# A change to a kernel

A Trainium2 kernel in Tile for eight cores. Each change is traced through the code before it is run; then its result is given, and at the end why.

## The inputs

From the reference program:

~~~python
kernel_name = 'mk_metaformer_d1_conv_nhwc384_1a5eb8'
_drawn_inputs = setup_float32
def setup_float32(seed: int = 0):
    np.random.seed(seed)
    _w = jnp.asarray
    def _rec_inputs():
        import jax
        import jax.numpy as jnp
        _gk = jax.random.key(0)
        x = -0.0005963 + 1.001 * jax.random.normal(jax.random.fold_in(_gk, 1), (8, 32, 32, 384), jnp.float32)
        return x
    x = _rec_inputs()
    def _L0_conv_setup():
        import jax, jax.numpy as jnp
        import numpy as np
        B, H, W, DIM = (8, 32, 32, 384)
        HEAD_DIM = 32
        NUM_HEADS = DIM // HEAD_DIM
        ATTN_DIM = NUM_HEADS * HEAD_DIM
        GP_NUM = 20
        key = jax.random.key(0)
        k1, k2, k3, k4 = jax.random.split(key, 4)
        x = jax.random.normal(k1, (B, H, W, DIM), dtype=jnp.float32)
        W_qkv = jax.random.normal(k2, (DIM, 3 * ATTN_DIM), dtype=jnp.float32) * DIM ** (-0.5)
        gp_w = jax.random.normal(k3, (GP_NUM, DIM), dtype=jnp.float32) * DIM ** (-0.5)
        t_param = jnp.ones((1,), dtype=jnp.float32)
        W_proj = jax.random.normal(k4, (ATTN_DIM, DIM), dtype=jnp.float32) * ATTN_DIM ** (-0.5)
        return {'x': x, 'W_qkv': W_qkv, 'gp_w': gp_w, 't_param': t_param, 'W_proj': W_proj}
    _L0_conv_all = _L0_conv_setup()
    _L0_conv_in = {k: v for k, v in _L0_conv_all.items() if k in ('W_qkv', 'gp_w', 't_param', 'W_proj', )}
    del _L0_conv_all
    def _L0_ffn_setup():
        import jax, jax.numpy as jnp
        import numpy as np
        D_MODEL = 384
        D_FF = 1536
        key = jax.random.key(0)
        k_x, k1, k2, k3, k4 = jax.random.split(key, 5)
        std = 0.02
        return {'x': jax.random.normal(k_x, (16, 2048, D_MODEL), dtype=jnp.float32), 'c_fc_1': std * jax.random.normal(k1, (1536, 32), dtype=jnp.float32), 'c_fc_2': std * jax.random.normal(k2, (1, 12), dtype=jnp.float32), 'c_proj_1': std * jax.random.normal(k3, (32, 1536), dtype=jnp.float32), 'c_proj_2': std * jax.random.normal(k4, (12, 1), dtype=jnp.float32)}
    _L0_ffn_all = _L0_ffn_setup()
    _L0_ffn_in = {k: v for k, v in _L0_ffn_all.items() if k in ('c_fc_1', 'c_fc_2', 'c_proj_1', 'c_proj_2', )}
    del _L0_ffn_all
    return {
        "x": x,
        "L0_conv_W_qkv": _L0_conv_in["W_qkv"],
        "L0_conv_gp_w": _L0_conv_in["gp_w"],
        "L0_conv_t_param": _L0_conv_in["t_param"],
        "L0_conv_W_proj": _L0_conv_in["W_proj"],
        "L0_ffn_c_fc_1": _L0_ffn_in["c_fc_1"],
        "L0_ffn_c_fc_2": _L0_ffn_in["c_fc_2"],
        "L0_ffn_c_proj_1": _L0_ffn_in["c_proj_1"],
        "L0_ffn_c_proj_2": _L0_ffn_in["c_proj_2"],
    }
def setup_float32(seed=0):
    import zlib
    import numpy as np
    out = dict(_drawn_inputs(seed))
    spreads = {}
    factors = {'L0_conv_gp_w': 8.0,
     'L0_ffn_c_fc_1': 8.0,
     'L0_ffn_c_fc_2': 8.0,
     'L0_ffn_c_proj_1': 8.0,
     'L0_ffn_c_proj_2': 8.0}
    for name, (base, spread) in spreads.items():
        noise = np.random.default_rng([zlib.crc32(name.encode()), seed]).standard_normal(out[name].shape)
        drawn = base * np.exp(spread * noise) if base else spread * noise
        out[name] = jnp.asarray(drawn.astype(out[name].dtype))
    for name, factor in factors.items():
        out[name] = (out[name] * factor).astype(out[name].dtype)
    return out
def setup_inputs():
    return {k: jnp.asarray(v).astype(jnp.bfloat16) for k, v in setup_float32(0).items()}
~~~

## The kernel

This version passes the check below.

~~~python
from concourse import bass, mybir
from concourse.masks import make_identity
from concourse.replica_groups import get_cc_xor_peer_info
BF = mybir.dt.bfloat16
F32 = mybir.dt.float32
AF = mybir.ActivationFunctionType
ALU = mybir.AluOpType
AX = mybir.AxisListType
NH = 12
NT = 8
GP = 20
SCALE = 32.0 ** -0.5
LEAD0 = 12
LEAD = 16
RAMP = (1, 9, 17, 25)
EARLY = 8
SEQ = [0, 2, 1, 3, 4, 6, 5, 7, 8, 10, 9, 11]
NDUP = 5
NWARM = 20
NKEEP = 128
PERM = [0, 2, 4, 6, 1, 3, 5, 7]
CHUNKS = [[0], [1], [2, 3], [4, 5], [6, 7]]
def input_shard_spec():
    return {"x": (("core_a", "core_b", "hbm"), None, None, None)}
def kernel(tc, ins, outs):
    nc = tc.nc
    x = ins["x"]
    out = outs[0]
    with tc.sbuf_pool(name="sb", bufs=1) as sb, tc.psum_pool(name="ps", bufs=2) as ps, \
            tc.sbuf_pool(name="wk", bufs=2) as wk:
        epool_cm = tc.sbuf_pool(name="ep", bufs=1)
        ep = epool_cm.__enter__()
        def pst(tag, dt=F32):
            n = 1024 if tag == "g" else 512
            return ps.tile([128, n if dt == F32 else 2 * n], dt, name="ps_" + tag, tag=tag,
                           bufs={"s": 3, "g": 2, "z": 1}[tag])
        xsb = sb.tile([128, NT, 416], BF, name="xsb")
        xv = x[0].rearrange("h w c -> (h w) c").rearrange("(t p) c -> p t c", p=128)
        tp = sb.tile([128, 1], BF, name="tp")
        wx = sb.tile([128, 3, 1184], BF, name="wx")
        gpin = sb.tile([GP, NH, 32], BF, name="gpin")
        wpx = sb.tile([128, 4, 416], BF, name="wpx")
        wpn = sb.tile([128, 3, 416], BF, name="wpn")
        f1 = sb.tile([128, 12, 32], BF, name="f1")
        p1 = sb.tile([32, 1536], BF, name="p1")
        c2 = sb.tile([32, 12], BF, name="c2")
        c2p = sb.tile([128, 12], BF, name="c2p")
        ms = tc.manual_schedule()
        ms.__enter__()
        nc.sync.dma_start(out=xsb[:, 0:2, 0:384], in_=xv[:, 0:2, :])
        nc.scalar.dma_start(out=xsb[:, 2:4, 0:384], in_=xv[:, 2:4, :])
        nc.sync.dma_start(out=xsb[:, 4:6, 0:384], in_=xv[:, 4:6, :])
        nc.scalar.dma_start(out=xsb[:, 6:8, 0:384], in_=xv[:, 6:8, :])
        nc.gpsimd.dma_start(out=tp[:], in_=ins["L0_conv_t_param"][:].unsqueeze(0).broadcast_to([128, 1]))
        nc.scalar.dma_start(out=gpin[:], in_=ins["L0_conv_gp_w"][:, :].flatten().rearrange("(h g d) -> g h d", h=NH, g=GP))
        nc.scalar.dma_start(out=c2[:], in_=ins["L0_ffn_c_fc_2"][:, :].broadcast_to([32, 12]))
        nc.sync.dma_start(out=wx[:, :, 0:1152], in_=ins["L0_conv_W_qkv"].rearrange("(k p) c -> p k c", p=128))
        nc.sync.dma_start(out=c2p[:], in_=ins["L0_ffn_c_proj_2"].rearrange("e o -> o e").broadcast_to([128, 12]))
        nc.sync.dma_start(out=wpn[:, :, 0:384], in_=ins["L0_conv_W_proj"].rearrange("(k p) c -> p k c", p=128))
        def late_loads():
            for q in range(4):
                nc.sync.dma_start(out=wpx[32 * q:32 * q + 32, :, 0:384],
                                  in_=ins["L0_conv_W_proj"][256:384, :].rearrange("(h d) c -> d h c", d=32))
            nc.sync.dma_start(out=f1[:], in_=ins["L0_ffn_c_fc_1"].rearrange("(i p) j -> p i j", p=128))
            nc.sync.dma_start(out=p1[:], in_=ins["L0_ffn_c_proj_1"][:, :])
        ident = sb.tile([128, 128], BF, name="ident")
        make_identity(nc, ident[:])
        mhalf = sb.tile([128, 4], F32, name="mhalf")
        nc.gpsimd.memset(mhalf[:], -0.5)
        mone = sb.tile([128, 4], F32, name="mone")
        nc.gpsimd.memset(mone[:], -1.0)
        ones = sb.tile([128, 32], BF, name="ones")
        nc.vector.memset(ones[:], 1.0)
        bd = sb.tile([128, 3, 4, GP], BF, name="bd")
        nc.vector.memset(bd[:], 0.0)
        gwt = sb.tile([128, NT, NH, 32], BF, name="gwt")
        nc.gpsimd.memset(gwt[:, :, :, GP:32], 0.0)
        gwzt = ep.tile([128, 2, 2, NT, 64], BF, name="gwzt")
        nc.vector.memset(gwzt[:], 0.0)
        epst = sb.tile([128, 1], F32, name="epst")
        nc.vector.memset(epst[:], 1e-6)
        tf = sb.tile([128, 4], F32, name="tf")
        rt = sb.tile([128, 1], F32, name="rt")
        dummy = sb.tile([128, 1], F32, name="dummy")
        nc.scalar.activation(tf[:, 0:1], tp[:], AF.Abs)
        nc.scalar.activation(tf[:, 1:2], tf[:, 0:1], AF.Exp, scale=-1.0)
        nc.scalar.activation(tf[:, 1:2], tf[:, 1:2], AF.Ln, bias=1.0)
        nc.scalar.activation(tf[:, 2:3], tp[:], AF.Relu)
        wz = ep.tile([128, 512], BF, name="wz")
        nc.vector.memset(wz[:], 0.0)
        pw = pst("g")
        def warm(n):
            for i in range(n):
                nc.tensor.matmul(pw[:, 0:512], lhsT=wz[:, 0:128], rhs=wz[:], start=True, stop=True)
        warm(NWARM)
        def warm_z(n):
            p = pst("z")
            for i in range(n):
                nc.tensor.matmul(p[:], lhsT=wz[:, 0:128], rhs=wz[:], start=True, stop=True)
        K1 = sb.tile([32, 32, 12], BF, name="K1")
        K2 = sb.tile([128, 32, 12], BF, name="K2")
        cs = sb.tile([32, 1], F32, name="cs")
        BDP = {}
        def make_bd(part):
            if part == 0:
                pg = BDP["p"] = pst("z", BF)
                for Q in range(3):
                    nc.tensor.transpose(pg[:, Q * 32:Q * 32 + GP],
                                        gpin[:, 4 * Q:4 * Q + 4, :].rearrange("g h d -> g (h d)"), ident[0:GP, 0:GP])
                return
            pg = BDP["p"]
            for j in range(4):
                r = slice(32 * j, 32 * j + 32)
                nc.vector.tensor_copy(bd[r, :, j, :], pg[r, 0:96].rearrange("p (q g) -> p q g", q=3)[:, :, 0:GP])
        def make_k():
            nc.vector.reduce_sum(cs[:], c2[:], axis=AX.X)
            nc.vector.tensor_scalar(cs[:], cs[:], 1.0 / 384.0, None, ALU.mult)
            nc.vector.tensor_scalar(K1[:], K1[:], cs[:], None, ALU.subtract)
        def make_m():
            pm = pst("z", BF)
            for kc in range(3):
                nc.tensor.transpose(pm[:, kc * 32:kc * 32 + 32],
                                    K1[:].rearrange("p j e -> p (j e)")[:, kc * 128:kc * 128 + 128], ident[0:32, 0:32])
            nc.vector.tensor_copy(wx[:, :, 1152:1184], pm[:, 0:96].rearrange("p (k j) -> p k j", k=3))
        mv = sb.tile([128, NT, 2], F32, name="mv")
        rstd = sb.tile([128, NT], F32, name="rstd")
        std = sb.tile([128, NT], F32, name="std")
        xh = sb.tile([128, NT, 384], BF, name="xh")
        xT = sb.tile([128, 3, 1024], BF, name="xT")
        pT = [pst("s", BF) for _ in range(3)]
        def l_stats(t):
            st = wk.tile([128, 6], F32, name="st", bufs=8)
            nc.vector.bn_stats(st[:], xsb[:, t, 0:384])
            return st
        def l_norm(t):
            nc.vector.tensor_scalar(xh[:, t, :], xsb[:, t, 0:384], mv[:, t, 0:1], rstd[:, t:t + 1], ALU.subtract, ALU.mult)
            for kc in range(3):
                nc.tensor.transpose(pT[kc][:, t * 128:(t + 1) * 128], xh[:, t, kc * 128:(kc + 1) * 128], ident[:])
        def l_rstd(a):
            nc.gpsimd.tensor_scalar(rstd[:, a], mv[:, a, 1], 1e-6, None, ALU.add)
            nc.gpsimd.tensor_tensor(rstd[:, a], rstd[:, a], mhalf[:, 0:4], ALU.pow)
        make_bd(0)
        sts = [l_stats(t) for t in range(4)]
        for t in range(4):
            nc.vector.bn_aggr(mv[:, t, :], sts[t][:])
        l_rstd(slice(0, 4))
        sts = [l_stats(t) for t in range(4, 8)]
        for t in range(4):
            nc.vector.bn_aggr(mv[:, 4 + t, :], sts[t][:])
        l_rstd(slice(4, 8))
        nc.gpsimd.affine_select(out=K1[:], in_=c2[:].unsqueeze(1).to_broadcast([32, 32, 12]), pattern=[[-1, 32], [0, 12]],
                                compare_op=ALU.is_equal, fill=0.0, base=0, channel_multiplier=1)
        for t in range(4):
            l_norm(t)
        make_bd(1)
        for t in range(4, 8):
            l_norm(t)
        warm(5)
        nc.scalar.activation(dummy[:], tf[:, 2:3], AF.Exp, scale=-1.0)
        nc.vector.tensor_copy(xT[:, 0, :], pT[0][:])
        nc.scalar.copy(xT[:, 1, :], pT[1][:])
        nc.vector.tensor_copy(xT[:, 2, :], pT[2][:])
        qkT = sb.tile([128, 3328], F32, name="qkT", tag="big", bufs=1)
        qkv_ = qkT[:].bitcast(BF)[:, 0:6144].rearrange("p (q w n) -> p q w n", q=3, w=2)
        qkR = ep.tile([128, 3, 2, 1024], BF, name="qkR")
        def rot_qk(Q):
            for a, b in ((0, 64), (64, 0)):
                nc.sync.dma_start(out=qkR[a:a + 64, Q, :, :], in_=qkv_[b:b + 64, Q, :, :])
        def qk_half(Q, w, half, tag, eng, p=None, po=0):
            if p is None:
                p = pst(tag)
            for kc in range(3):
                nc.tensor.matmul(p[:, po:po + 512], lhsT=wx[:, kc, w * 384 + Q * 128:w * 384 + Q * 128 + 128],
                                 rhs=xT[:, kc, half * 512:half * 512 + 512], start=(kc == 0), stop=(kc == 2))
            d = qkv_[:, Q, w, half * 512:half * 512 + 512]
            if eng == "a":
                nc.scalar.copy(d, p[:, po:po + 512])
            elif eng == "v":
                nc.vector.tensor_copy(d, p[:, po:po + 512])
        def qk_chunk(Q, w, c8):
            p = pst("s")
            for kc in range(3):
                nc.tensor.matmul(p[:, 0:128], lhsT=wx[:, kc, w * 384 + Q * 128:w * 384 + Q * 128 + 128],
                                 rhs=xT[:, kc, c8 * 128:c8 * 128 + 128], start=(kc == 0), stop=(kc == 2))
            nc.scalar.copy(qkv_[:, Q, w, c8 * 128:c8 * 128 + 128], p[:, 0:128])
        E = {}
        Z = {}
        GT = {}
        GZ = {}
        D = {}
        PVP = {}
        VV = {}
        nrm = sb.tile([128, 2, NH * NT], F32, name="nrm")
        rz = nrm[:, 0, :].rearrange("p (h t) -> p h t", h=NH)
        gwT = sb.tile([128, 3, 1024], BF, name="gwT")
        gwR = ep.tile([128, 3, 1024], BF, name="gwR")
        vsb = sb.tile([128, NT, 384], BF, name="vsb")
        outT = sb.tile([128, NH, 256], BF, name="outT")
        def s_half(h, mt, half):
            Q, j = divmod(SEQ[h], 4)
            src = qkv_
            if half == 0:
                E[h, mt] = ep.tile([128, 1024], BF, name="E", tag="E", bufs=29)
            elif h > 0 or mt >= NDUP:
                j = (j + 2) % 4
                src = qkR
            r = slice(32 * j, 32 * j + 32)
            p = pst("s")
            nc.tensor.matmul(p[:], lhsT=src[r, Q, 1, mt * 128:mt * 128 + 128],
                             rhs=src[r, Q, 0, half * 512:half * 512 + 512], start=True, stop=True)
            nc.scalar.activation(E[h, mt][:, half * 512:half * 512 + 512], p[:], AF.Exp, scale=SCALE)
        ZP = {}
        def zp_bank(w):
            if w not in ZP:
                ZP[w] = pst("z")
            return ZP[w]
        FRESH = {}
        def fresh(w):
            f = FRESH.setdefault(w, True)
            FRESH[w] = False
            return f
        def keep_warm(w, n):
            st = FRESH.get(w, True)
            nc.tensor.matmul(zp_bank(w)[:, 0:n], lhsT=wz[:, 0:128], rhs=wz[:, 0:n], start=st, stop=True,
                             skip_group_check=True)
        def z_part(h, mt):
            z = zp_bank(h - 2)
            st = fresh(h - 2)
            for nt in range(NT):
                nc.tensor.matmul(z[:, 256 + nt * 32:288 + nt * 32], lhsT=E[h, mt][:, nt * 128:nt * 128 + 128], rhs=ones[:],
                                 start=(st and nt == 0), stop=(mt == NT - 1), skip_group_check=True)
        def gz_buf(h):
            return gwzt[:, SEQ[h] % 2, (h // 4 * 2 + h % 2) % 2]
        def z_rec(h):
            nc.vector.reciprocal(rz[:, h, :], zp_bank(h - 2)[:, 256:512].rearrange("p (t c) -> p t c", c=32)[:, :, 0])
            o = 32 * (SEQ[h] % 2)
            nc.gpsimd.tensor_tensor(gz_buf(h)[:, :, o:o + GP], gwt[:, :, SEQ[h], 0:GP],
                                    rz[:, h, :].unsqueeze(2).to_broadcast([128, NT, GP]), ALU.mult)
        def z_tr(h, eng="a"):
            p = pst("s", BF)
            hi = SEQ[h] % 4 // 2
            for u in range(4):
                for half in range(2):
                    r = 64 * ((hi + half) % 2)
                    nc.tensor.transpose(p[r:r + 64, u * 128:u * 128 + 128], gz_buf(h)[:, 4 * half + u, :], ident[:],
                                        tile_position=(0, r))
            GT[h] = ep.tile([128, 512], BF, name="gzT", bufs=2)
            if eng == "a":
                nc.scalar.copy(GT[h][:], p[:, 0:512])
            else:
                nc.vector.tensor_copy(GT[h][:], p[:, 0:512])
        def g_half(h, mt, half):
            Q, j = divmod(SEQ[h], 4)
            src = gwT
            if half == 0:
                GZ[h, mt] = pst("g")
            else:
                j = (j + 2) % 4
                src = gwR
            r = slice(32 * j, 32 * j + 32)
            nc.tensor.matmul(GZ[h, mt][:, half * 512:half * 512 + 512], lhsT=src[r, Q, mt * 128:mt * 128 + 128],
                             rhs=GT[h][r, :], start=True, stop=True)
        def ttr(h, mt):
            if mt == 0:
                D[h] = wk.tile([128, NT], F32, name="D", bufs=3)
            e = E[h, mt]
            nc.vector.tensor_tensor_reduce(out=e[:], in0=GZ[h, mt][:], in1=e[:], scale=1.0, scalar=1e-8, op0=ALU.mult,
                                           op1=ALU.add, accum_out=D[h][:, mt:mt + 1])
        def vprep(h, a, b):
            rd = wk.tile([128, NT], F32, name="rd", bufs=3)
            n = b - a
            nc.gpsimd.tensor_tensor(rd[:, 0:n], D[h][:, a:b], mone[:, 0:n], ALU.pow)
            vv = wk.tile([128, 4, 32], BF, name="vv", bufs=3)
            nc.gpsimd.tensor_tensor(vv[:, 0:n, :], vsb[:, a:b, 32 * SEQ[h]:32 * SEQ[h] + 32],
                                    rd[:, 0:n].unsqueeze(2).to_broadcast([128, n, 32]), ALU.mult)
            for m in range(a, b):
                VV[h, m] = vv[:, m - a, :]
        def pv(h, mt):
            z = zp_bank(h)
            st = fresh(h)
            for q in range(4):
                nc.tensor.matmul(z[32 * q:32 * q + 32, 0:256], lhsT=VV[h, mt],
                                 rhs=E[h, mt][:, q * 256:q * 256 + 256], start=st, stop=(mt == NT - 1),
                                 tile_position=(0, 32 * q), skip_group_check=True)
        def pv_evac(h):
            nc.scalar.copy(outT[:, SEQ[h], :], zp_bank(h)[:, 0:256])
        LGE = {}
        def lg_part(Q, half, p=None, po=0, part=3):
            if p is None:
                p = pst("s")
            for u in range(4 if part & 1 else 0):
                t = 4 * half + u
                nc.tensor.matmul(p[:, po + u * 80:po + u * 80 + 80], lhsT=qkv_[:, Q, 0, t * 128:t * 128 + 128],
                                 rhs=bd[:, Q, :, :].rearrange("p j g -> p (j g)"), start=True, stop=True,
                                 skip_group_check=True)
            if not part & 2:
                return
            lg = wk.tile([128, 16, GP], BF, name="lge")
            nc.scalar.activation(lg[:].rearrange("p a g -> p (a g)"), p[:, po:po + 320], AF.Exp, scale=rt[:])
            LGE[Q, half] = lg
        gsum = nrm[:, 1, :].rearrange("p (q f a) -> p q f a", q=3, f=2)
        def lg_norm(Q, half):
            lg = LGE[Q, half]
            s = gsum[:, Q, half, :]
            nc.vector.reduce_sum(s, lg[:], axis=AX.X)
            nc.vector.reciprocal(s, s)
            nc.gpsimd.tensor_tensor(gwt[:, 4 * half:4 * half + 4, 4 * Q:4 * Q + 4, 0:GP],
                                    lg[:].rearrange("p (t j) g -> p t j g", t=4),
                                    s.rearrange("p (t j) -> p t j", t=4).unsqueeze(3).to_broadcast([128, 4, 4, GP]), ALU.mult)
        def lg_tr(Q, eng):
            p = pst("s", BF)
            for t in range(NT):
                nc.tensor.transpose(p[:, t * 128:t * 128 + 128],
                                    gwt[:, t, 4 * Q:4 * Q + 4, :].rearrange("p j g -> p (j g)"), ident[:])
            if eng == "a":
                nc.scalar.copy(gwT[:, Q, :], p[:])
            else:
                nc.vector.tensor_copy(gwT[:, Q, :], p[:])
            for a, b in ((0, 64), (64, 0)):
                nc.sync.dma_start(out=gwR[a:a + 64, Q, :], in_=gwT[b:b + 64, Q, :])
        nc.vector.tensor_tensor(tf[:, 1:2], tf[:, 1:2], tf[:, 2:3], ALU.add)
        nc.vector.reciprocal(rt[:], tf[:, 1:2])
        nc.vector.scalar_tensor_tensor(std[:], mv[:, :, 1], 1e-6, rstd[:], ALU.add, ALU.mult)
        make_k()
        pq = pst("g")
        pk = pst("g")
        qk_half(0, 0, 0, None, "a", pq, 0)
        qk_half(0, 1, 0, None, "v", pk, 0)
        qk_half(0, 0, 1, None, "a", pq, 512)
        qk_half(0, 1, 1, None, "v", pk, 512)
        rot_qk(0)
        late_loads()
        make_m()
        warm_z(3)
        FV = {}
        def f_v(t):
            u = t % 2
            if u == 0:
                FV["p"] = pst("g")
            p = FV["p"]
            for kc in range(3):
                nc.tensor.matmul(p[:, u * 512:u * 512 + 416], lhsT=xT[:, kc, t * 128:t * 128 + 128],
                                 rhs=wx[:, kc, 768:1184], start=(kc == 0), stop=(kc == 2))
            if u == 1:
                pv3 = p[:].rearrange("p (u c) -> p u c", u=2)
                nc.vector.tensor_copy(vsb[:, t - 1:t + 1, :], pv3[:, :, 0:384])
                for v in range(2):
                    nc.vector.tensor_scalar(xsb[:, t - 1 + v, 384:416], pv3[:, v, 384:416], std[:, t - 1 + v:t + v], None,
                                            ALU.mult)
        def f_lg():
            p = pst("g")
            for part in (1, 2):
                for half in range(2):
                    lg_part(0, half, p, 512 * half, part)
        def f_qk(Q, w, half):
            if half == 0:
                FV["qk"] = pst("g")
            p = FV["qk"]
            qk_half(Q, w, half, None, None, p, 512 * half)
            if half == 1:
                nc.vector.tensor_copy(qkv_[:, Q, w, :], p[:])
        fill = {0: [(f_v, 0)], 1: [(f_v, 1)], 2: [(f_lg,)], 3: [(f_v, 2), (lg_norm, 0, 0)], 4: [(f_v, 3), (lg_norm, 0, 1)],
                5: [(f_qk, 1, 0, 0)], 6: [(f_qk, 1, 0, 1), (lg_tr, 0, "v")], 7: [(f_v, 4)], 8: [(f_v, 5)],
                9: [(z_rec, 0), (f_qk, 1, 1, 0)], 10: [(z_tr, 0, "v"), (f_qk, 1, 1, 1), (rot_qk, 1), (f_v, 6)], 11: [(f_v, 7)]}
        for e in range(LEAD0):
            s_half(*divmod(e, NT), 0)
            s_half(*divmod(e, NT), 1)
            if e >= 2 and e - 2 < NT:
                z_part(0, e - 2)
            for f, *ar in fill.get(e, []):
                f(*ar)
        f1T = sb.tile([64, 6, 128], BF, name="f1T")
        p1T = sb.tile([128, 12, 32], BF, name="p1T")
        WPT = wk.tile([128, 3, 384], BF, name="wpT", bufs=1)
        def x_f1():
            p = pst("s", BF)
            for k in range(6):
                nc.tensor.transpose(p[0:64, k * 128:k * 128 + 128], f1[:, 2 * k:2 * k + 2, :].rearrange("p i j -> p (i j)"),
                                    ident[:])
            nc.scalar.copy(f1T[:].rearrange("p k i -> p (k i)"), p[0:64, 0:768])
        def x_p1():
            p = pst("s", BF)
            for i in range(12):
                nc.tensor.transpose(p[:, i * 32:i * 32 + 32], p1[:, i * 128:i * 128 + 128], ident[0:32, 0:32])
            nc.scalar.copy(p1T[:].rearrange("p i j -> p (i j)"), p[:, 0:384])
        def x_wpt(kc):
            p = pst("s", BF)
            for Q in range(3):
                nc.tensor.transpose(p[:, Q * 128:Q * 128 + 128], wpn[:, Q, kc * 128:kc * 128 + 128], ident[:])
            nc.scalar.copy(WPT[:, kc, :], p[:, 0:384])
        def x_wpm():
            p = pst("s")
            for Q in range(2):
                for kc in range(3):
                    nc.tensor.matmul(p[:, Q * 32:Q * 32 + 32], lhsT=WPT[:, kc, 128 * Q:128 * Q + 128], rhs=wx[:, kc, 1152:1184],
                                     start=(Q == 0 and kc == 0), stop=(kc == 2), skip_group_check=True)
            for h in range(4):
                for kc in range(3):
                    for q in range(4):
                        nc.tensor.matmul(p[32 * q:32 * q + 32, 64 + h * 32:96 + h * 32],
                                         lhsT=WPT[:, kc, 256 + 32 * h:288 + 32 * h], rhs=wx[:, kc, 1152:1184],
                                         start=False, stop=(kc == 2), tile_position=(0, 32 * q), skip_group_check=True)
            nc.scalar.copy(wpn[:, 0:2, 384:416], p[:, 0:64].rearrange("p (h j) -> p h j", h=2))
            nc.scalar.copy(wpx[:, :, 384:416], p[:, 64:192].rearrange("p (h j) -> p h j", h=4))
        def x_k2():
            for r in range(4):
                rr = slice(32 * r, 32 * r + 32)
                nc.gpsimd.affine_select(out=K2[rr], in_=c2p[rr].unsqueeze(1).to_broadcast([32, 32, 12]),
                                        pattern=[[-1, 32], [0, 12]], compare_op=ALU.is_equal, fill=0.0, base=0,
                                        channel_multiplier=1)
        t32 = {}
        def x_gelu_table():
            nc.scalar.activation(dummy[:], tf[:, 2:3], AF.Gelu)
        outN = sb.tile([128, 2, 4, 256], BF, name="outN")
        PA = {}
        def x_nat(h):
            Q, j = divmod(SEQ[h], 4)
            for q in range(4):
                nc.sync.dma_start(out=outN[32 * j:32 * j + 32, Q, q, :], in_=outT[32 * q:32 * q + 32, SEQ[h], :])
        def x_proj(t):
            if not t32:
                t32["t"] = sb.tile([128, 3328], F32, name="t32", tag="big", bufs=1)
            p = pst("s")
            for Q in range(2):
                nc.tensor.matmul(p[:, 0:416], lhsT=outN[:, Q, t // 2, (t % 2) * 128:(t % 2) * 128 + 128],
                                 rhs=wpn[:, Q, :], start=(Q == 0), stop=False, skip_group_check=True)
            nc.tensor.matmul(p[:, 0:416], lhsT=ident[:], rhs=xsb[:, t, :], start=False, stop=True, skip_group_check=True)
            nc.scalar.copy(t32["t"][:, t * 416:t * 416 + 416], p[:, 0:416])
        okb = sb.tile([128, 2, 2 * NH * NT], BF, name="okb")
        fsum = sb.tile([1, 1], F32, name="fsum")
        flag = sb.tile([1, 1], mybir.dt.int32, name="flag")
        COND = {}
        def x_range():
            n = nrm[:].rearrange("p a b -> p (a b)")
            nc.gpsimd.tensor_scalar(okb[:, 0, :], n, 2.0 ** -60, None, ALU.is_ge)
            nc.gpsimd.tensor_scalar(okb[:, 1, :], n, 2.0 ** 60, None, ALU.is_le)
            nc.gpsimd.tensor_tensor(okb[:, 0, :], okb[:, 0, :], okb[:, 1, :], ALU.mult)
        def x_flag():
            p = pst("s")
            nc.tensor.matmul(p[0:1, 0:2 * NH * NT], lhsT=ones[:, 0:1], rhs=okb[:, 0, :], start=True, stop=True)
            nc.vector.reduce_sum(fsum[:], p[0:1, 0:2 * NH * NT], axis=AX.X)
            nc.vector.tensor_scalar(flag[:], fsum[:], 128.0 * 2 * NH * NT - 0.5, None, ALU.is_lt)
        def x_cond():
            COND["v"] = nc.values_load(flag[0:1, 0:1],
                                       skip_runtime_bounds_check_because="only a branch condition, never an address")
        extras = {}
        def add(s, f, *a):
            extras.setdefault(s, []).append((f, a))
        for w in range(2):
            for c8 in range(8):
                add(24 + 8 * w + c8, qk_chunk, 2, w, c8)
        add(17, lg_part, 1, 0)
        add(19, lg_part, 1, 1)
        add(20, lg_norm, 1, 0)
        add(21, lg_norm, 1, 1)
        add(24, lg_tr, 1, "v")
        add(39, rot_qk, 2)
        add(41, lg_part, 2, 0)
        add(43, lg_part, 2, 1)
        add(44, lg_norm, 2, 0)
        add(45, lg_norm, 2, 1)
        add(49, lg_tr, 2, "v")
        add(47, x_k2)
        add(52, x_f1)
        add(54, x_p1)
        add(57, x_wpt, 0)
        add(59, x_wpt, 1)
        add(61, x_wpt, 2)
        add(65, x_wpm)
        add(84, x_gelu_table)
        for k in range(4):
            add(88 + 2 * k, x_proj, PERM[k])
        add(86, x_range)
        add(88, x_flag)
        add(91, x_cond)
        NS = NH * NT
        emitted = LEAD0
        hdone = 2 * LEAD0
        zdone = NT - 1
        later = {}
        pvq = {}
        win = {"w": -1, "open": 0, "z": [(1, m) for m in range(NT) if 8 + m > zdone], "p": []}
        def at(s, f, *a):
            later.setdefault(s, []).append((f, a))
        def run(fl):
            for f, a in fl:
                f(*a)
        def window(s, mid):
            w = win["w"]
            if w >= NH or s < win["open"]:
                run(mid)
                return
            zav = [u for u in win["z"] if 8 * u[0] + u[1] <= emitted - 2 or emitted == NS]
            pav = [u for u in win["p"] if pvq.get(u, 1000) <= s]
            rem = len(win["z"]) + len(win["p"])
            left = max(1, 8 * w + 10 - s + 1)
            n = max(2, -(-rem // left)) if w < NH - 1 else 4
            if w < 0:
                n = 3
            first, second = (zav, pav) if len(win["z"]) >= len(win["p"]) else (pav, zav)
            if len(first) < 2 <= len(second):
                first, second = second, first
            take = (first + second)[:n]
            for u in [u for u in take if u in zav]:
                z_part(*u)
                win["z"].remove(u)
            run(mid)
            if take:
                keep_warm(w, NKEEP)
            for u in [u for u in take if u in pav]:
                pv(*u)
                win["p"].remove(u)
            if not win["z"] and not win["p"]:
                if w >= 0:
                    pv_evac(w)
                    if w < 8:
                        at(s + 1, x_nat, w)
                if w + 2 < NH:
                    at(s + 1, z_rec, w + 2)
                    at(s + 2, z_tr, w + 2)
                win["w"] = w = w + 1
                win["open"] = s + 2 if w < NH - 1 else s + 1
                win["z"] = [(w + 2, m) for m in range(NT)] if w + 2 < NH else []
                win["p"] = [(w, m) for m in range(NT)] if w < NH else []
        if True:
            for s in range(NS + 6):
                if s >= NS and win["w"] >= NH:
                    break
                want = min(2 * NS, 2 * (LEAD0 + s + 1) + sum(s >= r for r in RAMP))
                es = list(range(hdone, want))
                hdone = max(hdone, want)
                emitted = hdone // 2
                ev = later.pop(s, [])
                if s < NS:
                    h, mt = divmod(s, NT)
                    for half in range(2):
                        g_half(h, mt, half)
                for e in es:
                    s_half(*divmod(e // 2, NT), e % 2)
                run([x for x in ev if x[0] is z_rec])
                run([x for x in ev if x[0] is z_tr])
                if s < NS:
                    ttr(h, mt)
                    if mt % 2 == 1:
                        vprep(h, mt - 1, mt + 1)
                        for m in (mt - 1, mt):
                            pvq[h, m] = s + (3 if s < NS - 3 else 2)
                window(s, [x for x in ev if x[0] not in (z_rec, z_tr)] + extras.pop(s, []))
        assert not later and not extras, (later, extras)
        epool_cm.__exit__(None, None, None)
        tl = tc.sbuf_pool(name="tl", bufs=1)
        tl_ = tl.__enter__()
        def slow_head(sp, h, oner, gws, gp0):
            r = slice(0, 32)
            r1 = slice(0, 1)
            wst = sp.tile([128, 3, 2, 32], BF, name="wst")
            for w in range(2):
                nc.sync.dma_start(out=wst[:, :, w, :], in_=wx[:, :, bass.ds(h * 32 + w * 384, 32)])
            vst = sp.tile([128, NT, 32], BF, name="vst")
            nc.sync.dma_start(out=vst[:], in_=vsb[:, :, bass.ds(h * 32, 32)])
            gph = sp.tile([32, GP], BF, name="gph")
            nc.sync.dma_start(out=gph[:], in_=gp0[:, bass.ds(h * GP, GP)])
            sqk = sp.tile([32, 2, 1024], BF, name="sqk")
            for w in range(2):
                for half in range(2):
                    p = pst("s")
                    for kc in range(3):
                        nc.tensor.matmul(p[0:32, :], lhsT=wst[:, kc, w, :], rhs=xT[:, kc, half * 512:half * 512 + 512],
                                         start=(kc == 0), stop=(kc == 2))
                    nc.scalar.copy(sqk[:, w, half * 512:half * 512 + 512], p[0:32, :])
            mx = sp.tile([128, NT], F32, name="mx")
            mxb = sp.tile([128, NT], BF, name="mxb")
            for t in range(NT):
                p = pst("g")
                for half in range(2):
                    nc.tensor.matmul(p[:, half * 512:half * 512 + 512], lhsT=sqk[r, 0, t * 128:t * 128 + 128],
                                     rhs=sqk[r, 1, half * 512:half * 512 + 512], start=True, stop=True)
                nc.vector.reduce_max(mx[:, t:t + 1], p[:], axis=AX.X)
            nc.vector.tensor_scalar(mxb[:], mx[:], -1.0, None, ALU.mult)
            p = pst("s", BF)
            for t in range(NT):
                nc.tensor.transpose(p[0:1, t * 128:t * 128 + 128], mxb[:, t:t + 1], ident[:])
            row = sp.tile([1, 1024], BF, name="row")
            nc.scalar.copy(row[:], p[0:1, :])
            e = sp.tile([128, NT, 1024], BF, name="es")
            for mt in range(NT):
                for half in range(2):
                    hs = slice(half * 512, half * 512 + 512)
                    p = pst("s")
                    nc.tensor.matmul(p[:], lhsT=sqk[r, 1, mt * 128:mt * 128 + 128], rhs=sqk[r, 0, hs], start=True, stop=False)
                    nc.tensor.matmul(p[:], lhsT=oner[r1, :], rhs=row[r1, hs], start=False, stop=True)
                    nc.scalar.activation(e[:, mt, hs], p[:], AF.Exp, scale=SCALE)
            z = pst("z")
            for mt in range(NT):
                for nt in range(NT):
                    nc.tensor.matmul(z[:, nt * 32:nt * 32 + 32], lhsT=e[:, mt, nt * 128:nt * 128 + 128], rhs=ones[:],
                                     start=(mt == 0 and nt == 0), stop=(mt == NT - 1), skip_group_check=True)
            rzs = sp.tile([128, NT], F32, name="rzs")
            nc.vector.reciprocal(rzs[:], z[:, 0:256].rearrange("p (t c) -> p t c", c=32)[:, :, 0])
            p = pst("s")
            for t in range(NT):
                nc.tensor.matmul(p[:, t * GP:t * GP + GP], lhsT=sqk[:, 0, t * 128:t * 128 + 128], rhs=gph[:],
                                 start=(t == 0), stop=True, skip_group_check=True)
            pg = p[:, 0:NT * GP].rearrange("p (t g) -> p t g", t=NT)
            mg = sp.tile([128, 2, NT], F32, name="mg")
            lgs = sp.tile([128, NT, GP], F32, name="lgs")
            nc.vector.reduce_max(mg[:, 0, :], pg, axis=AX.X)
            nc.vector.tensor_tensor(lgs[:], pg, mg[:, 0, :].unsqueeze(2).to_broadcast([128, NT, GP]), ALU.subtract)
            nc.scalar.activation(lgs[:], lgs[:], AF.Exp, scale=rt[:])
            nc.vector.reduce_sum(mg[:, 1, :], lgs[:], axis=AX.X)
            nc.vector.reciprocal(mg[:, 1, :], mg[:, 1, :])
            nc.vector.tensor_tensor(gws[:, 0, :, 0:GP], lgs[:], mg[:, 1, :].unsqueeze(2).to_broadcast([128, NT, GP]), ALU.mult)
            nc.vector.tensor_tensor(gws[:, 1, :, 0:GP], gws[:, 0, :, 0:GP], rzs[:].unsqueeze(2).to_broadcast([128, NT, GP]),
                                    ALU.mult)
            gT = sp.tile([32, 2, 1024], BF, name="gT")
            for w in range(2):
                p = pst("s", BF)
                for t in range(NT):
                    nc.tensor.transpose(p[0:32, t * 128:t * 128 + 128], gws[:, w, t, :], ident[:])
                nc.scalar.copy(gT[:, w, :], p[0:32, :])
            d = sp.tile([128, 2, NT], F32, name="ds")
            for mt in range(NT):
                p = pst("g")
                for half in range(2):
                    nc.tensor.matmul(p[:, half * 512:half * 512 + 512], lhsT=gT[:, 0, mt * 128:mt * 128 + 128],
                                     rhs=gT[:, 1, half * 512:half * 512 + 512], start=True, stop=True)
                nc.vector.tensor_tensor_reduce(out=e[:, mt, :], in0=p[:], in1=e[:, mt, :], scale=1.0, scalar=1e-8,
                                               op0=ALU.mult, op1=ALU.add, accum_out=d[:, 0, mt:mt + 1])
            nc.vector.reciprocal(d[:, 1, :], d[:, 0, :])
            vs = sp.tile([128, NT, 32], BF, name="vs")
            nc.vector.tensor_tensor(vs[:], vst[:], d[:, 1, :].unsqueeze(2).to_broadcast([128, NT, 32]),
                                    ALU.mult)
            z = pst("z")
            for mt in range(NT):
                for q in range(4):
                    nc.tensor.matmul(z[32 * q:32 * q + 32, 0:256], lhsT=vs[:, mt, :], rhs=e[:, mt, q * 256:q * 256 + 256],
                                     start=(mt == 0), stop=(mt == NT - 1), tile_position=(0, 32 * q), skip_group_check=True)
            nc.scalar.copy(outT[:, bass.ds(h, 1), :].rearrange("p a n -> p (a n)"), z[:, 0:256])
        with tc.If(COND["v"] != 0):
            with tc.sbuf_pool(name="slow", bufs=1) as sp:
                oner = sp.tile([1, 128], BF, name="oner")
                nc.vector.memset(oner[:], 1.0)
                gws = sp.tile([128, 2, NT, 32], BF, name="gws")
                nc.vector.memset(gws[:], 0.0)
                gp0 = sp.tile([32, NH * GP], BF, name="gp0")
                for j in range(4):
                    nc.sync.dma_start(out=gp0[:].rearrange("p (q j g) -> p q j g", q=3, j=4)[:, :, j, :],
                                      in_=bd[32 * j:32 * j + 32, :, j, :])
                with tc.For_i(0, NH, 1) as h:
                    slow_head(sp, h, oner, gws, gp0)
                for h in range(8):
                    x_nat(h)
                for k in range(4):
                    x_proj(PERM[k])
                x_gelu_table()
        tt = t32["t"]
        mv2 = sb.tile([128, NT, 2], F32, name="mv2")
        rs2 = sb.tile([128, NT], F32, name="rs2")
        yb = sb.tile([128, NT, 2, 32], BF, name="yb")
        yT = sb.tile([64, 1024], BF, name="yT")
        zT = sb.tile([128, 1024], BF, name="zT")
        osb = xh
        outg = tl_.tile([128, 8, NT, 384], BF, name="outg")
        PP = {}
        def t_proj(ks, banks):
            if ks[0] >= 4:
                for k, bk in zip(ks, banks):
                    t = PERM[k]
                    nc.tensor.matmul(bk, lhsT=ident[:], rhs=xsb[:, t, :], start=True, stop=False, skip_group_check=True)
                    for Q in range(2):
                        nc.tensor.matmul(bk, lhsT=outN[:, Q, t // 2, (t % 2) * 128:(t % 2) * 128 + 128],
                                         rhs=wpn[:, Q, :], start=False, stop=False, skip_group_check=True)
            for h in range(EARLY, NH):
                for k, bk in zip(ks, banks):
                    t = PERM[k]
                    q = t // 2
                    nc.tensor.matmul(bk, lhsT=outT[32 * q:32 * q + 32, SEQ[h], (t % 2) * 128:(t % 2) * 128 + 128],
                                     rhs=wpx[32 * q:32 * q + 32, SEQ[h] - 8, :], start=(h == EARLY and ks[0] < 4),
                                     stop=(h == NH - 1), skip_group_check=True)
            for k, bk in zip(ks, banks):
                PP[k] = bk
        def tvw(k):
            t = PERM[k]
            return tt[:, t * 416:t * 416 + 416]
        def t_add(k):
            if k < 4:
                nc.vector.tensor_tensor(tvw(k), PP[k], tvw(k), ALU.add)
            else:
                nc.scalar.copy(tvw(k), PP[k])
        def t_bn(k):
            st = wk.tile([128, 6], F32, name="st", bufs=8)
            nc.vector.bn_stats(st[:], tvw(k)[:, 0:384])
            nc.vector.bn_aggr(mv2[:, k, :], st[:])
        def t_stat(ks):
            for k in ks:
                t_bn(k)
            a = slice(ks[0], ks[-1] + 1)
            nc.gpsimd.tensor_scalar(rs2[:, a], mv2[:, a, 1], 1e-5, None, ALU.add)
            nc.gpsimd.tensor_tensor(rs2[:, a], rs2[:, a], mhalf[:, 0:len(ks)], ALU.pow)
        I32 = mybir.dt.int32
        nw = sb.tile([128, 3, NT], F32, name="nw")
        def t_rsqrt(a, b):
            v, hv, t, y = nw[:, 0, a:b], nw[:, 1, a:b], nw[:, 2, a:b], rs2[:, a:b]
            nc.vector.tensor_scalar(v, mv2[:, a:b, 1], 1e-5, None, ALU.add)
            nc.vector.tensor_scalar(hv, v, -0.5, None, ALU.mult)
            nc.vector.tensor_scalar(y.bitcast(I32), v.bitcast(I32), 1, None, ALU.logical_shift_right)
            nc.vector.tensor_scalar(y.bitcast(I32), y.bitcast(I32), -1, 0x5F3759DF, ALU.mult, ALU.add)
            for _ in range(3):
                nc.vector.tensor_tensor(t, y, y, ALU.mult)
                nc.vector.tensor_tensor(t, t, hv, ALU.mult)
                nc.vector.scalar_tensor_tensor(y, t, 1.5, y, ALU.add, ALU.mult)
        def t_y(ks):
            py = pst("s", BF)
            n = len(ks) * 128
            for i, k in enumerate(ks):
                nc.vector.tensor_scalar(yb[:, k, :, :], tvw(k)[:, 384:416].unsqueeze(1).to_broadcast([128, 2, 32]),
                                        rs2[:, k:k + 1], None, ALU.mult)
                nc.tensor.transpose(py[0:64, i * 128:i * 128 + 128], yb[:, k, :, :].rearrange("p r j -> p (r j)"), ident[:])
            nc.vector.tensor_copy(yT[:, ks[0] * 128:ks[0] * 128 + n], py[0:64, 0:n])
        FP = {}
        def f_first(ks, u):
            n = len(ks) * 128
            cc_ = slice(ks[0] * 128, ks[0] * 128 + n)
            nb = 3 if len(ks) == 1 else 2
            p = pst("g")
            for b in range(nb):
                for r in range(2):
                    nc.tensor.matmul(p[:, r * 512 + b * n:r * 512 + b * n + n],
                                     lhsT=f1T[32 * r:32 * r + 32, nb * u + b, :], rhs=yT[32 * r:32 * r + 32, cc_],
                                     start=True, stop=True, skip_group_check=True)
            hT = wk.tile([128, 2, 512], BF, name="hT", bufs=3)
            nc.scalar.activation(hT[:, :, 0:nb * n], p[:].rearrange("p (r x) -> p r x", r=2)[:, :, 0:nb * n], AF.Gelu)
            FP[ks[0], u] = hT
        def f_second(ks, u):
            n = len(ks) * 128
            nb = 3 if len(ks) == 1 else 2
            hT = FP.pop((ks[0], u))
            if u == 0:
                FP[ks[0]] = pst("s")
            pz = FP[ks[0]]
            for b in range(nb):
                for r in range(2):
                    cnt = 2 * (nb * u + b) + r
                    w = cnt % 4
                    nc.tensor.matmul(pz[32 * w:32 * w + 32, 0:n], lhsT=p1T[:, cnt, :],
                                     rhs=hT[:, r, b * n:b * n + n], start=(cnt < 4), stop=(cnt >= 8),
                                     tile_position=(0, 32 * w), skip_group_check=True)
        def f_out(ks):
            n = len(ks) * 128
            nc.vector.tensor_copy(zT[:, ks[0] * 128:ks[0] * 128 + n], FP[ks[0]][:, 0:n])
            for k in ks:
                po = pst("z" if k % 2 else "s")
                nc.tensor.matmul(po[:, 0:384], lhsT=zT[:, k * 128:k * 128 + 128], rhs=K2[:].rearrange("p j e -> p (j e)"),
                                 start=True, stop=True)
                nc.vector.tensor_tensor(osb[:, k, :], po[:, 0:384], tvw(k)[:, 0:384], ALU.add)
        C0, C1, C2, C3, C4 = CHUNKS
        pa, pb = pst("g"), pst("g")
        t_proj((0, 1, 2, 3), [pa[:, 0:416], pa[:, 512:928], pb[:, 0:416], pb[:, 512:928]])
        t_proj((4, 5), [pst("s")[:, 0:416], pst("s")[:, 0:416]])
        t_add(0)
        t_stat([0])
        t_add(1)
        t_stat([1])
        t_add(4)
        t_add(5)
        t_y(C0)
        t_add(2)
        f_first(C0, 0)
        t_add(3)
        f_first(C0, 1)
        t_y(C1)
        t_bn(2)
        t_bn(3)
        f_second(C0, 0)
        f_first(C1, 0)
        f_second(C0, 1)
        f_out(C0)
        t_rsqrt(2, 4)
        f_first(C1, 1)
        f_second(C1, 0)
        t_y(C2)
        f_second(C1, 1)
        f_out(C1)
        f_first(C2, 0)
        f_first(C2, 1)
        t_bn(4)
        t_bn(5)
        t_proj((6,), [pst("s")[:, 0:416]])
        f_second(C2, 0)
        f_first(C2, 2)
        t_rsqrt(4, 6)
        t_y(C3)
        t_add(6)
        t_proj((7,), [pst("z")[:, 0:416]])
        t_add(7)
        f_second(C2, 1)
        f_first(C3, 0)
        f_second(C2, 2)
        f_out(C2)
        t_bn(6)
        t_bn(7)
        f_first(C3, 1)
        f_second(C3, 0)
        t_rsqrt(6, 8)
        f_first(C3, 2)
        f_second(C3, 1)
        t_y(C4)
        f_first(C4, 0)
        f_second(C3, 2)
        f_out(C3)
        f_first(C4, 1)
        f_second(C4, 0)
        f_first(C4, 2)
        f_second(C4, 1)
        f_second(C4, 2)
        f_out(C4)
        ms.__exit__(None, None, None)
        ov = out.rearrange("b h w c -> b (h w) c").rearrange("b (q two p) c -> b p two q c", p=128, two=2)
        with tc.collective(replica_groups=[list(range(8))], shared_outs=[outg[:]], sems=NT) as cc:
            for arm in tc.SwitchCoreId([mybir.EngineType.Pool, mybir.EngineType.SP]):
                rank = arm.logical % 8
                if rank == 0:
                    cc.wait_entry_barrier(synchronizes=[])
                    for k in range(NT):
                        inc = 0
                        for r in range(1, 8):
                            me = get_cc_xor_peer_info(arm.logical ^ r, r, node_id_4=arm.node_id_4)
                            inc += bin(me.peer_dma_mask).count("1")
                        for ko in ([0, 1] if k == 0 else [k + 1] if k < NT - 1 else []):
                            nc.sync.dma_start(out=ov[0, :, ko // 4, ko % 4, :], in_=osb[:, ko, :])
                        cc.wait_inc(cc.sems[k], inc, acquire=[outg[:, r, k, :] for r in range(1, 8)])
                        nc.sync.dma_start(out=ov[1:8, :, k // 4, k % 4, :].rearrange("b p c -> p b c"), in_=outg[:, 1:8, k, :])
                else:
                    peer = get_cc_xor_peer_info(arm.logical, rank, node_id_4=arm.node_id_4)
                    for k in range(NT):
                        cc.remote_dma(outg[:, rank, k, :], osb[:, k, :], remote_sem=cc.sems[k], pid=peer.peer_pid,
                                      routing_id=peer.peer_routing_id, dma_engine_mask=peer.peer_dma_mask)
        tl.__exit__(None, None, None)
~~~

## The check

Each version is built for the chip and then run in the instruction-level simulator with its race detector on. The run must end, and the outputs must be finite and agree with the reference within bounds. A version can fail by a data race, a semaphore race, a deadlock, NaN or inf, wrong values, a read of memory that it has not written, or a refusal by the build. The simulator fills memory that was never written with NaN and refuses most reads of bytes that still belong to an earlier tile. Tile gives a tile its slot at its first write; tiles of one tag take their slots in the order in which the code first writes them, while other ready work may be reordered; a deadlock over slots is found when the kernel is built. The race detector takes semaphore waits and drains, with what follows from them, as order. Queue order serves between TensorE's matmuls and transposes, except in the row-tile case below; on another engine it does not order a compute instruction's write after an earlier compute instruction's read, whatever the distance. It also counts as data races, when nothing orders them, two engines on one PSUM bank and 32-partition quadrant, reads included; two matmuls from different row tiles of one tiling mode into one bank and quadrant; and two Pool instructions in which different Q7 cores both read or both write the same 16 partitions, the cores being counted from each operand's start partition. A wait on an engine's compute instruction covers its earlier compute instructions. Most reads of SBUF or PSUM bytes last written under another tensor's name are refused, padding included.

## Change 1, to the kernel above

~~~diff
--- before.py
+++ after.py
@@ -662,15 +662,15 @@
         osb = xh
         outg = tl_.tile([128, 8, NT, 384], BF, name="outg")
         PP = {}
-        def t_proj(ks, banks):
-            if ks[0] >= 4:
+        def t_proj(ks, banks, part=3):
+            if ks[0] >= 4 and part & 1:
                 for k, bk in zip(ks, banks):
                     t = PERM[k]
                     nc.tensor.matmul(bk, lhsT=ident[:], rhs=xsb[:, t, :], start=True, stop=False, skip_group_check=True)
                     for Q in range(2):
                         nc.tensor.matmul(bk, lhsT=outN[:, Q, t // 2, (t % 2) * 128:(t % 2) * 128 + 128],
                                          rhs=wpn[:, Q, :], start=False, stop=False, skip_group_check=True)
-            for h in range(EARLY, NH):
+            for h in range(EARLY, NH) if part & 2 else ():
                 for k, bk in zip(ks, banks):
                     t = PERM[k]
                     q = t // 2
@@ -709,14 +709,16 @@
                 nc.vector.tensor_tensor(t, y, y, ALU.mult)
                 nc.vector.tensor_tensor(t, t, hv, ALU.mult)
                 nc.vector.scalar_tensor_tensor(y, t, 1.5, y, ALU.add, ALU.mult)
-        def t_y(ks):
-            py = pst("s", BF)
-            n = len(ks) * 128
+        PY = {}
+        def t_ya(ks):
+            py = PY[ks[0]] = pst("s", BF)
             for i, k in enumerate(ks):
                 nc.vector.tensor_scalar(yb[:, k, :, :], tvw(k)[:, 384:416].unsqueeze(1).to_broadcast([128, 2, 32]),
                                         rs2[:, k:k + 1], None, ALU.mult)
                 nc.tensor.transpose(py[0:64, i * 128:i * 128 + 128], yb[:, k, :, :].rearrange("p r j -> p (r j)"), ident[:])
-            nc.vector.tensor_copy(yT[:, ks[0] * 128:ks[0] * 128 + n], py[0:64, 0:n])
+        def t_yb(ks):
+            n = len(ks) * 128
+            nc.vector.tensor_copy(yT[:, ks[0] * 128:ks[0] * 128 + n], PY[ks[0]][0:64, 0:n])
         FP = {}
         def f_first(ks, u):
             n = len(ks) * 128
@@ -745,11 +747,11 @@
                     nc.tensor.matmul(pz[32 * w:32 * w + 32, 0:n], lhsT=p1T[:, cnt, :],
                                      rhs=hT[:, r, b * n:b * n + n], start=(cnt < 4), stop=(cnt >= 8),
                                      tile_position=(0, 32 * w), skip_group_check=True)
-        def f_out(ks):
+        def f_out(ks, tag=None):
             n = len(ks) * 128
             nc.vector.tensor_copy(zT[:, ks[0] * 128:ks[0] * 128 + n], FP[ks[0]][:, 0:n])
             for k in ks:
-                po = pst("z" if k % 2 else "s")
+                po = pst(tag or ("z" if k % 2 else "s"))
                 nc.tensor.matmul(po[:, 0:384], lhsT=zT[:, k * 128:k * 128 + 128], rhs=K2[:].rearrange("p j e -> p (j e)"),
                                  start=True, stop=True)
                 nc.vector.tensor_tensor(osb[:, k, :], po[:, 0:384], tvw(k)[:, 0:384], ALU.add)
@@ -763,48 +765,53 @@
         t_stat([1])
         t_add(4)
         t_add(5)
-        t_y(C0)
+        t_ya(C0)
         t_add(2)
+        t_yb(C0)
         f_first(C0, 0)
+        t_stat([2])
+        t_ya(C1)
         t_add(3)
         f_first(C0, 1)
-        t_y(C1)
-        t_bn(2)
-        t_bn(3)
+        t_yb(C1)
+        t_stat([3])
         f_second(C0, 0)
         f_first(C1, 0)
         f_second(C0, 1)
+        t_bn(4)
         f_out(C0)
-        t_rsqrt(2, 4)
         f_first(C1, 1)
+        b67 = [pst("z")[:, 0:416], pst("z")[:, 0:416]]
+        t_proj((6, 7), b67, 1)
+        t_ya(C2)
+        t_yb(C2)
+        t_bn(5)
+        f_first(C2, 0)
         f_second(C1, 0)
-        t_y(C2)
         f_second(C1, 1)
-        f_out(C1)
-        f_first(C2, 0)
+        t_proj((6, 7), b67, 2)
+        t_rsqrt(4, 6)
+        f_out(C1, "s")
+        t_add(6)
+        t_add(7)
+        t_ya(C3)
         f_first(C2, 1)
-        t_bn(4)
-        t_bn(5)
-        t_proj((6,), [pst("s")[:, 0:416]])
+        t_yb(C3)
         f_second(C2, 0)
+        t_bn(6)
+        t_bn(7)
         f_first(C2, 2)
-        t_rsqrt(4, 6)
-        t_y(C3)
-        t_add(6)
-        t_proj((7,), [pst("z")[:, 0:416]])
-        t_add(7)
         f_second(C2, 1)
         f_first(C3, 0)
         f_second(C2, 2)
         f_out(C2)
-        t_bn(6)
-        t_bn(7)
+        t_rsqrt(6, 8)
         f_first(C3, 1)
         f_second(C3, 0)
-        t_rsqrt(6, 8)
+        t_ya(C4)
+        t_yb(C4)
         f_first(C3, 2)
         f_second(C3, 1)
-        t_y(C4)
         f_first(C4, 0)
         f_second(C3, 2)
         f_out(C3)
~~~

### Trace

Step 1, the hunks.
- `t_proj(ks, banks, part=3)`: bit 1 gates the opening matmuls (`ident`, `outN`/`wpn`), bit 2 gates the heads loop over `outT`/`wpx`. `PP[k] = bk` still runs on each call.
- `t_y` is split into `t_ya` (tag "s" tile, `yb`, transposes, kept in `PY`) and `t_yb` (copy to `yT`).
- `f_out(ks, tag=None)`: an optional tag for `po`.
- The tail order is rewritten. `t_rsqrt(2, 4)` goes, replaced by `t_stat([2])` and `t_stat([3])`. `t_proj((6,), …)` on "s" and `t_proj((7,), …)` on "z" become `b67 = [pst("z")[:, 0:416], pst("z")[:, 0:416]]` with two `t_proj` calls, parts 1 and 2. `f_out(C1, "s")`.

Step 2, `t_proj` defaults. The first two calls keep part=3. For `(0,1,2,3)`, `ks[0] >= 4` is false and the heads loop starts with `start=(h == EARLY and ks[0] < 4)`. For `(4,5)`, opening and heads both run. `range(...) if part & 2 else ()` parses as the whole iterable, so part 1 skips the heads. For `(6,7)`, part 1 opens with start=True, and part 2 adds with start=False and stops at h=11. The accumulation is arithmetically complete. `PP` gets the same banks twice.

Step 3, `t_ya`/`t_yb`. Column offsets in `py` are i*128 in both; `n` is defined in `t_yb`, and `t_ya` does not use it. `PY[ks[0]]` is set before each `t_yb`: C0, C1, C2, C3 and C4 each show the pair in that order. Each `f_first` of a chunk comes after that chunk's `t_yb`. For C0, `t_yb(C0)` precedes `f_first(C0, 0)`. For C3, `t_yb(C3)` precedes `f_first(C3, 0)`. No read goes ahead of its writer.

Step 4, statistics. `rs2[:, 2:3]` and `rs2[:, 3:4]` now come from `t_stat` through Pool `ALU.pow` with `mhalf[:, 0:1]`, the same SBUF operands as chunk 0's call. `t_add(2)` precedes `t_stat([2])`, `t_add(3)` precedes `t_stat([3])`, and `t_ya(C2)` follows both. `t_bn(4)` and `t_bn(5)` follow `t_add(4)` and `t_add(5)` and precede `t_rsqrt(4, 6)`, which precedes `t_ya(C3)`. `t_bn(6)` and `t_bn(7)` follow `t_add(6)` and `t_add(7)` and precede `t_rsqrt(6, 8)`, which precedes `t_ya(C4)`. Every `rs2` column is written before use.

Step 5, slots of tag "s" (3 slots). Order of first writes: proj 4, proj 5, py C0, py C1, FP C0, po 0, py C2, FP C1, po 1, py C3, FP C2, po 2, FP C3, py C4, po 4, and so on.
- py C1 needs proj 4, freed by `t_add(4)`, which is earlier.
- FP C0 needs proj 5, freed by `t_add(5)`, earlier.
- po 0 needs py C0, freed by `t_yb(C0)`, earlier.
- py C2 needs py C1, freed by `t_yb(C1)`.
- FP C1 needs FP C0, whose last reader is the `zT` copy in `f_out(C0)`, earlier.
- po 1 needs po 0, freed in `f_out(C0)`.
- py C3, FP C2, po 2, FP C3 and py C4 need py C2, FP C1, po 1, py C3 and FP C2 in turn. Each last reader is issued earlier: `f_out(C2)` copies FP C2 before `t_ya(C4)`.

No cycle on this tag.

Step 6, tag "g" and `hT`. `f_first(C0, 0)` takes the slot of `pa` after `t_add(0)` and `t_add(1)`; `f_first(C0, 1)` takes `pb` after `t_add(2)` and `t_add(3)`. Both are issued earlier. Later `f_first` tiles are freed by their Gelu. For `hT` (3 slots), the most live at once is C1 u=0, C1 u=1 and C2 u=0; the fourth, `f_first(C2, 1)`, comes after `f_second(C1, 0)` and `f_second(C1, 1)`. This holds.

Step 7, tag "z". `pst` is not in the diff: `bufs={"s": 3, "g": 2, "z": 1}[tag]`, with one 2 KiB bank per "z" tile. Can two "z" tiles be open together? Name them A (k=6) and B (k=7). `t_proj((6, 7), b67, 1)` runs `for k, bk in zip(ks, banks)`:
- k=6: `ident` matmul into A takes the only slot, then Q=0 and Q=1 into A.
- k=7: `ident` matmul into B is B's first write, so it needs the slot that A holds.

A's accessors are these three matmuls, the part 2 matmuls into A for h=8, 9, 10, 11, and `t_add(6)`, which is `nc.scalar.copy(tvw(k), PP[k])`. A is released only after all of them.

Step 8, where those accessors lie in order. The tail is inside `ms = tc.manual_schedule()`; `ms.__exit__` comes after `f_out(C4)`. In the written order TensorE meets B's `ident` matmul first, then C2's transposes, `f_first(C2, 0)`, `f_second(C1, 0)`, `f_second(C1, 1)`, and only then `t_proj((6, 7), b67, 2)`. In part 2 the loop over h puts k=6 before k=7, but all of it stands behind B's first matmul. So:
- B's first matmul waits for A's release.
- A's release waits for `t_add(6)` on ScalarE.
- `t_add(6)` waits for A's h=11 matmul with stop.
- That matmul is on TensorE behind B's first matmul.

The cycle closes on one queue. The Trainium skill describes MATMULs as kept in program order, with only LDWEIGHTS pulled ahead, so the chip offers no way round it either.

Step 9, could the scheduler hoist part 2 of A ahead of B's opening? A's heads matmuls do not depend on B's data, so a free reordering would escape. Manual scheduling as named keeps the written order; its definition is not printed. The old code had one "z" tile open at a time: `t_proj((7,), …)` opened and closed it with part=3 and `t_add(7)` followed at once. That pattern gave the slot back, and the new one does not.

Step 10, the rest of "z". `f_out(C1, "s")` keeps po 1 off "z" while A and B are meant to be open, so the slot was considered there, but only against po 1 and not for A against B. `f_out(C2)` k=3, `f_out(C3)` k=5 and `f_out(C4)` k=7 use "z" after `t_add(7)`; none would add a cycle.

Step 11, weighing. The values, statistics, "s", "g" and `hT` slots close. The one fault is two partial sums held open in a tag with a single slot, with the second's first write ahead of the first's last uses on TensorE. It is met while the kernel is built, before any value exists, and holds on every schedule that keeps the written order. The forecast is a slot deadlock; the residue is a scheduler that would reorder part 2.

Verdict before the run: it deadlocks (chance of passing: 5 in 100).

### Result

The version deadlocked.

~~~text
concourse.bass_interp.DeadlockException: Deadlock detected!
Tile ps_z_3927 (needed by I-3931, InstMatmult from kernel.py::669) is waiting for a slot of tag 'z' of pool 'ps' (bufs=1); all of that tag's slots are held by ps_z_3926.
If the tiles on a line above must be live at the same time, raise bufs= for their tag or give some of them another tag.
Core 0, ins I-3932, InstMatmult from kernel.py::671 deadlocked waiting for instruction I-3931, InstMatmult from kernel.py::669 to start in instruction I-3932
Core 0, ins I-3933, InstMatmult from kernel.py::671 deadlocked waiting for instruction I-3932, InstMatmult from kernel.py::671 to start in instruction I-3933
Core 0, ins I-3936, InstMatmult from kernel.py::718 deadlocked waiting for instruction I-3933, InstMatmult from kernel.py::671 to start in instruction I-3936
Core 0, ins I-3938, InstMatmult from kernel.py::718 deadlocked waiting for instruction I-3936, InstMatmult from kernel.py::718 to start in instruction I-3938
Core 0, ins I-3939, InstTensorCopy from kernel.py::721 deadlocked waiting for instruction I-3936, InstMatmult from kernel.py::718 to complete in instruction I-3939
Core 0, ins I-3939, InstTensorCopy from kernel.py::721 deadlocked waiting for instruction I-3938, InstMatmult from kernel.py::718 to complete in instruction I-3939
Core 0, ins I-3941, InstBNStats from kernel.py::692 deadlocked waiting for instruction I-3939, InstTensorCopy from kernel.py::721 to start in instruction I-3941
Core 0, ins I-3942, InstBNStatsAggregate from kernel.py::693 deadlocked waiting for instruction I-3941, InstBNStats from kernel.py::692 to complete in instruction I-3942
Core 0, ins I-3944, InstMatmult from kernel.py::730 deadlocked waiting for instruction I-3939, InstTensorCopy from kernel.py::721 to complete in instruction I-3944
Core 0, ins I-3944, InstMatmult from kernel.py::730 deadlocked waiting for instruction I-3938, 
~~~

## Trying a fix

Steps 7 and 8 found it: `ps_z_3926` is tile A and holds the only `z` slot, while `ps_z_3927` is tile B, whose `ident` matmul I-3931 waits for it. The repair can supply both banks together; one two-bank `g` tile does.

~~~diff
--- before.py
+++ after.py
@@ -782,5 +782,6 @@
         f_out(C0)
         f_first(C1, 1)
-        b67 = [pst("z")[:, 0:416], pst("z")[:, 0:416]]
+        pc = pst("g")
+        b67 = [pc[:, 0:416], pc[:, 512:928]]
         t_proj((6, 7), b67, 1)
         t_ya(C2)
~~~

The two sums lie in separate banks of one `g` tile. With two `g` slots it waits for the Gelu of `f_first(C1, 0)`, and `f_first(C2, 0)` for that of `f_first(C1, 1)`; `f_first(C2, 1)` stands after `t_add(7)`. PSUM stays at eight banks, and rows 64 and 96 never share a bank. The `s` and `hT` orders close again on a recount. The residue is a fault that the deadlock hid. Chance of passing: 90 in 100.

The patched version passed the check.

The run confirms that the build now ends and the check passes; the patched version was not run on a chip. The patch cures the fault and keeps the early opening and late closing of both sums. It gives up a "g" slot in between: `f_first(C2, 0)` waits for the Gelu of `f_first(C1, 1)`. `f_first(C2, 1)` needs one of the two slots back, and both the Gelu of `f_first(C2, 0)` and `t_add(7)` are written before it. Opening k=7 only after `t_add(6)` would also break the cycle, but would lose part of the split.

## Why change 1 failed

The rule is that a tile takes its slot at its first write and gives it back after its last use; with one "z" slot in `pst`, a second sum cannot be opened before the first is copied out. In the kernel before change 1, `t_proj((7,), ...)` opened and closed its "z" tile in one call, and `t_add(7)` followed at once, so one "z" tile was open at a time.

On a chip. The build stops while the instructions are being ordered, so no program exists and nothing reaches a chip.

The trace in hindsight. Step 7 decided it, with step 8 closing the cycle. The three matmuls that step 7 counts into the first tile fit I-3931 being the waiting instruction. Step 9 has a slip: the old `t_proj` has no `part` argument, and its call for k=7 simply did both halves. The "s" order in step 5 and the three live `hT` tiles in step 6 hold on a recount, and the patched version, which leaves both as they were, passed. Step 9 rested on what `manual_schedule` does, which is not printed; the message, with the matmuls queued in written order behind I-3931, shows that no reordering escaped. Step 10's remark that the slot "was considered there" is a guess about intent.

To carry over. When a PSUM accumulation is split into an opening and a closing part over several tiles, count the tiles of each tag that are open between the parts against its slots, and check that no first write stands in an engine's queue ahead of the last use that would free its slot, or ahead of an instruction on which that last use depends. Here the last use, `t_add(6)`, is on ScalarE, and the matmul it waits for is on TensorE behind the first write.
